# A change to a kernel

A Trainium2 kernel in Tile for eight cores. Each change is traced through the code before it is run; then its result is given, and at the end why.

## The inputs

From the reference program:

~~~python
kernel_name = 'mk_recurrent_d1_jaxref_r8_89405d'
_drawn_inputs = setup_float32
def setup_float32(seed: int=0):
    np.random.seed(seed)
    _w = jnp.asarray
    def _L0_attn_setup():
        import jax, jax.numpy as jnp
        import numpy as np
        D = 128
        H = 16
        DH = D // H
        key = jax.random.key(0)
        ks = jax.random.split(key, 7)
        s = 0.02
        return {'z': jax.random.normal(ks[0], (8, 128, D), dtype=jnp.float32), 'ln_w': jnp.ones((D,), dtype=jnp.float32), 'ln_b': jnp.zeros((D,), dtype=jnp.float32), 'W_qkv': jax.random.normal(ks[1], (D, 3 * D), dtype=jnp.float32) * s, 'b_qkv': jnp.zeros((3 * D,), dtype=jnp.float32), 'W_proj': jax.random.normal(ks[2], (D, D), dtype=jnp.float32) * s, 'b_proj': jnp.zeros((D,), dtype=jnp.float32)}
    _L0_attn_in = _L0_attn_setup()
    def _L0_ffn_setup():
        import jax, jax.numpy as jnp
        import numpy as np
        from jax import lax
        D = 128
        H = 512
        E = 8
        TOPK = 2
        key = jax.random.key(0)
        ks = jax.random.split(key, 7)
        s = 0.02
        return {'x': jax.random.normal(ks[0], (2, 256, D), dtype=jnp.float32), 'W1': jax.random.normal(ks[1], (E, D, H), dtype=jnp.float32) * s, 'b1': jnp.zeros((E, H), dtype=jnp.float32), 'W2': jax.random.normal(ks[2], (E, H, D), dtype=jnp.float32) * s, 'b2': jnp.zeros((E, D), dtype=jnp.float32), 'Wr': jax.random.normal(ks[3], (D, E), dtype=jnp.float32) * s, 'br': jnp.zeros((E,), dtype=jnp.float32)}
    _L0_ffn_in = _L0_ffn_setup()
    _d = {'L0_attn_z': _L0_attn_in['z'], 'L0_attn_ln_w': _L0_attn_in['ln_w'], 'L0_attn_ln_b': _L0_attn_in['ln_b'], 'L0_attn_W_qkv': _L0_attn_in['W_qkv'], 'L0_attn_b_qkv': _L0_attn_in['b_qkv'], 'L0_attn_W_proj': _L0_attn_in['W_proj'], 'L0_attn_b_proj': _L0_attn_in['b_proj'], 'L0_ffn_W1': _L0_ffn_in['W1'], 'L0_ffn_b1': _L0_ffn_in['b1'], 'L0_ffn_W2': _L0_ffn_in['W2'], 'L0_ffn_b2': _L0_ffn_in['b2'], 'L0_ffn_Wr': _L0_ffn_in['Wr'], 'L0_ffn_br': _L0_ffn_in['br']}
    _x0 = _d['L0_attn_z']
    _d['L0_attn_z'] = jax.random.normal(jax.random.fold_in(jax.random.key(0), 1), (4, 1024, 128), dtype=_x0.dtype)
    del _x0
    return _d
def setup_float32(seed=0):
    import zlib
    import numpy as np
    out = dict(_drawn_inputs(seed))
    spreads = {'L0_attn_ln_w': (1.0, 0.6),
     'L0_attn_ln_b': (0.0, 0.8),
     'L0_attn_b_qkv': (0.0, 0.8),
     'L0_attn_b_proj': (0.0, 0.8),
     'L0_ffn_b1': (0.0, 0.8),
     'L0_ffn_b2': (0.0, 0.1),
     'L0_ffn_br': (0.0, 0.1)}
    factors = {'L0_attn_W_qkv': 8.0, 'L0_attn_W_proj': 8.0, 'L0_ffn_W1': 2.961, 'L0_ffn_W2': 2.671}
    for name, (base, spread) in spreads.items():
        noise = np.random.default_rng([zlib.crc32(name.encode()), seed]).standard_normal(out[name].shape)
        drawn = base * np.exp(spread * noise) if base else spread * noise
        out[name] = jnp.asarray(drawn.astype(out[name].dtype))
    for name, factor in factors.items():
        out[name] = (out[name] * factor).astype(out[name].dtype)
    return out
def setup_inputs():
    return {k: jnp.asarray(v).astype(jnp.bfloat16) for k, v in setup_float32(0).items()}
~~~

## The kernel

This version passes the check below. Parts that the changes do not touch are left out, as marked.

~~~python
import math
from contextlib import ExitStack
import concourse.bass as bass
import concourse.tile as tile
from concourse import mybir
from concourse.libnrt import (
    PhysicalAddress,
    get_dma_mask_from_physical,
    logical_to_physical_core_id,
)
FP32 = mybir.dt.float32
BF16 = mybir.dt.bfloat16
# ... lines 13 to 16 left out
AX = mybir.AxisListType
P = 128
D = 128
H = 16
DH = 8
E = 8
HID = 512
EPS = 1e-5
LOG2E = 1.4426950408889634
QSCALE = 128.0 * LOG2E / math.sqrt(DH)
EXP_SCALE = math.log(2.0) / 128.0
EXP_STEPS = (0, 43, 85)
EXP_W = (331 / 1024, 259.5 / 1024, 206 / 1024)
EXP_BIAS = 127 * 128
DEN_LO = 1e-30
DEN_HI = 1e30
def input_shard_spec():
    return {"L0_attn_z": (("core_a", "core_b"), None, None)}
def kernel(tc, ins, outs):
# ... lines 36 to 51 stand in the diff
    w1raw = const.tile([P, E, HID], BF16, name="w1raw")
    w1last = const.tile([P, E, HID], BF16, name="w1last")
    w1 = const.tile([P, E, HID], BF16, name="w1")
    w2 = const.tile([P, E, 4, D], BF16, name="w2")
    wqkv = const.tile([P, 3 * D], BF16, name="wqkv")
    wp = const.tile([P, D], BF16, name="wp")
    wr = const.tile([P, E], BF16, name="wr")
    b2 = const.tile([E, D], BF16, name="b2")
# ... lines 60 to 62 left out
    bqk = const.tile([1, 2 * D], BF16, name="bqk")
    bpb = const.tile([P, D], BF16, name="bpb")
    brb = const.tile([P, E], BF16, name="brb")
    W1 = ins["L0_ffn_W1"]
    W2 = ins["L0_ffn_W2"]
    row = lambda ap: ap.rearrange("(o c) -> o c", o=1)
    col = lambda ap: ap.rearrange("(p o) -> p o", o=1)
    nc.sync.dma_start(out=xall[:, 0:4, :], in_=z[0, bass.ds(off_own, 512), :].rearrange("(p n) d -> p n d", n=4))
    nc.sync.dma_start(out=xall[:, 4:8, :], in_=z[0, bass.ds(off_oth, 512), :].rearrange("(p n) d -> p n d", n=4))
    def load_w1(eng, e0, e1):
# ... lines 73 to 198 stand in the diff
    wts = const.tile([P, 4, E], FP32, name="wts")
    wtb = const.tile([P, 4, E], BF16, name="wtb")
    wT = const.tile([E, 512], BF16, name="wT")
    yacc = const.tile([P, 4, D], FP32, name="yacc")
    qp = const.tile([P, 4, 2, 512], BF16, name="qp")
    kp = const.tile([P, 4, 1024], BF16, name="kp")
    w1v = w1[:].rearrange("p e (h c) -> p e c h", c=4)
    def zn_half(hf):
        tp = transpose4(zp, hf * 4)
        nc.vector.tensor_scalar(out=znT[:, hf * 512:(hf + 1) * 512], in0=tp[:], scalar1=lnw32[:, 0:1],
                                scalar2=lnw32[:, 1:2], op0=ALU.mult, op1=ALU.add)
    def router():
        rps = psA.tile([P, 5, E], FP32, name="rps", tag="av")
        for n in range(4):
# ... lines 213 to 224 stand in the diff
        msk = work.tile([P, 4, E], FP32, name="msk", tag="msk")
        nc.vector.tensor_tensor(out=msk[:], in0=lg[:], in1=top8[:, :, 1:2].broadcast_to([P, 4, E]), op=ALU.is_ge)
        nc.vector.tensor_sub(lg[:], lg[:], top8[:, :, 0:1].broadcast_to([P, 4, E]))
        th = work.tile([P, 4, E], FP32, name="th", tag="th")
        nc.scalar.activation(th[:], lg[:], ACT.Tanh, scale=0.5)
        dn = work.tile([P, 4, E], FP32, name="dn", tag="dn")
        nc.vector.tensor_scalar(out=dn[:], in0=th[:], scalar1=-1.0, scalar2=1.0, op0=ALU.mult, op1=ALU.add)
        nc.vector.reciprocal(dn[:], dn[:])
        nc.vector.scalar_tensor_tensor(out=lg[:], in0=th[:], scalar=1.0, in1=dn[:], op0=ALU.add, op1=ALU.mult)
        nc.vector.tensor_mul(lg[:], lg[:], msk[:])
        rsum = work.tile([P, 4], FP32, name="rsum", tag="rsum")
        nc.vector.tensor_reduce(out=rsum[:], in_=lg[:], axis=AX.X, op=ALU.add)
        nc.vector.reciprocal(rsum[:], rsum[:])
        nc.vector.tensor_mul(wts[:], lg[:], rsum[:].rearrange("p (n o) -> p n o", o=1).broadcast_to([P, 4, E]))
        nc.vector.tensor_copy(wtb[:], wts[:])
        tp2 = psA.tile([E, 512], BF16, name="tp2", tag="av")
        for n in range(4):
            nc.tensor.transpose(tp2[:, n * P:(n + 1) * P], wtb[:, n, :], ident)
        nc.vector.tensor_copy(wT[:], tp2[:])
        yps = psA.tile([P, 4, D], FP32, name="yps", tag="av")
        for n in range(4):
            nc.tensor.matmul(yps[:, n, :], lhsT=wT[:, n * P:(n + 1) * P], rhs=b2[:], start=(n == 0), stop=True,
                             skip_group_check=True)
        nc.vector.tensor_copy(yacc[:], yps[:])
    def qk_bias():
        bcol_ps = psA.tile([P, 8], FP32, name="bcol_ps", tag="av")
        for i, (bp_) in enumerate((bqp, bkp)):
            for g in range(4):
                nc.tensor.matmul(bcol_ps[:, i * 4 + g:i * 4 + g + 1], lhsT=bp_[:, g].rearrange("p j r -> p (j r)"),
                                 rhs=one[:], start=True, stop=True)
        nc.vector.tensor_copy(bcol[:], bcol_ps[:])
# ... lines 256 to 261 stand in the diff
                c = self.cp * 2 + ci
                sl = self.ps[:, ci * 512:(ci + 1) * 512]
                nc.tensor.matmul(sl, lhsT=w1v[:, self.e, c, :], rhs=xnT[:], start=True, stop=True)
        def act(self):
            ht = htp.tile([P, 1024], BF16, name="ht", tag="ht")
            nc.scalar.activation(ht[:], self.ps[:], ACT.Gelu)
            self.hts[self.cp] = ht
        def use(self):
            if self.cp == 0:
                return
            e, hts = self.e, self.hts
            yps = psA.tile([P, 4, D], FP32, name="yps", tag="av")
            for n in range(4):
                for c in range(4):
                    nc.tensor.matmul(yps[:, n, :],
# ... lines 277 to 285 stand in the diff
        def fill(self):
            self.ps = psS.tile([P, 1024], FP32, name="kps", tag="S")
            for i in range(2):
                nc.tensor.matmul(self.ps[:, i * 512:(i + 1) * 512], lhsT=wkp[:, self.g].rearrange("p j r -> p (j r)"),
                                 rhs=znT[:, i * 512:(i + 1) * 512], start=True, stop=True)
        def act(self):
            nc.vector.tensor_scalar(out=kp[:, self.g, :], in0=self.ps[:], scalar1=bcol[:, 4 + self.g:5 + self.g],
# ... lines 293 to 311 stand in the diff
            for c in range(8):
                nc.tensor.matmul(self.ps[:, c * P:(c + 1) * P], lhsT=znT[:, c * P:(c + 1) * P],
                                 rhs=wqkv[:, 256:384], start=(c % 4 == 0), stop=True, skip_group_check=True)
# ... lines 315 to 328 stand in the diff
        def jobs(self, qb, on_dve=()):
            return [ExpJob(self, qb, g, cp, hp, (g * 8 + cp * 2 + hp) in on_dve)
                    for g in range(4) for cp in range(4) for hp in range(2)]
    class ExpJob:
        def __init__(self, att, qb, g, cp, hp, dve):
            self.att, self.qb, self.g, self.cp, self.hp, self.dve = att, qb, g, cp, hp, dve
            self.lag = 3 if dve else 0
        def fill(self):
            self.ps = psS.tile([P, 2, 2, 256], FP32, name="S", tag="S")
            for ci in range(2):
                c = self.cp * 2 + ci
                for jj in range(2):
                    r = 64 * jj
                    nc.tensor.matmul(self.ps[:, jj, ci, :], lhsT=kp[r:r + 64, self.g, c * P:(c + 1) * P],
                                     rhs=self.att.qt[r:r + 64, self.g, self.hp, self.qb * 256:(self.qb + 1) * 256],
                                     start=True, stop=True)
        def act(self):
            if self.dve:
                u = utp.tile([P, 3, 2, 2, 256], I16, name="u", tag="u")
                nc.vector.tensor_scalar(out=u[:, 0], in0=self.ps[:], scalar1=EXP_BIAS, scalar2=0.0, op0=ALU.add,
                                        op1=ALU.max)
# ... lines 350 to 356 stand in the diff
                self.terms = [(vaug, pt)]
        def use(self):
            att, cp, hp, g = self.att, self.cp, self.hp, self.g
            key = (self.qb, g)
            start = key not in att.av
            if start:
                att.av[key] = psA.tile([P, 2, 256], FP32, name="av", tag="av")
                att.left[key] = 8
            av = att.av[key]
            for t, (v, p) in enumerate(self.terms):
                for jj in range(2):
                    h = g * 4 + jj * 2 + hp
                    for ci in range(2):
                        r = 32 * (jj * 2 + ci)
                        nc.tensor.matmul(av[r:r + 32, hp, :], lhsT=v[:, cp * 2 + ci, h, :], rhs=p[:, jj, ci, :],
# ... lines 372 to 396 stand in the diff
        for k in range(min(3, n)):
            jobs[k].fill()
        for k in range(0, n + 6, 2):
            for m in (k, k + 1):
# ... lines 401 to 498 stand in the diff
            for g in range(4):
                for j in range(4):
                    r = 32 * j
                    sp = psS.tile([P, 1024], FP32, name="sp", tag="S")
                    for i in range(2):
                        nc.tensor.matmul(sp[:, i * 512:(i + 1) * 512], lhsT=qp[r:r + 8, g, j % 2, n * P:(n + 1) * P],
                                         rhs=kp[r:r + 8, g, i * 512:(i + 1) * 512], start=True, stop=True)
                    mx = work.tile([P, 1], FP32, name="mx", tag="mx")
                    nc.vector.tensor_reduce(out=mx[:], in_=sp[:], axis=AX.X, op=ALU.max)
                    nc.vector.tensor_scalar(out=smax[:, n, g, r + 8:r + 9], in0=mx[:], scalar1=-1.0, scalar2=None,
                                            op0=ALU.mult)
        for g in range(4):
            tp = psA.tile([P, 512], BF16, name="tp", tag="av")
            for n in range(4):
                nc.tensor.transpose(tp[:, n * P:(n + 1) * P], smax[:, n, g, :], ident)
# ... lines 514 to 543 stand in the diff
~~~

## The check

Each version is built for the chip and then run in the instruction-level simulator with its race detector on. The run must end, and the outputs must be finite and agree with the reference within bounds. A version can fail by a data race, a semaphore race, a deadlock, NaN or inf, wrong values, a read of memory that it has not written, or a refusal by the build. The simulator fills memory that was never written with NaN and refuses most reads of bytes that still belong to an earlier tile. Tile gives a tile its slot at its first write; tiles of one tag take their slots in the order in which the code first writes them, while other ready work may be reordered; a deadlock over slots is found when the kernel is built.

## Change 1, to the kernel above

~~~diff
--- before.py
+++ after.py
@@ -36,16 +36,20 @@
     nc = tc.nc
     out = outs[0]
     z = ins["L0_attn_z"]
+    ET = mybir.EngineType
     pid = nc.sync.partition_id()
     half = nc.sync.snap(pid % 2)
     off_own = half * 512
     off_oth = 512 - half * 512
     ctx = ExitStack()
+    order_ctx = ExitStack()
+    order_ctx.enter_context(tc.manual_schedule(engines={ET.PE, ET.Activation, ET.DVE, ET.Pool}))
     const = ctx.enter_context(tc.tile_pool(name="const", bufs=1))
     work = ctx.enter_context(tc.tile_pool(name="work", bufs=2))
     ptp = ctx.enter_context(tc.tile_pool(name="ptp", bufs=6))
     utp = ctx.enter_context(tc.tile_pool(name="utp", bufs=4))
-    htp = ctx.enter_context(tc.tile_pool(name="htp", bufs=6))
+    ywp = ctx.enter_context(tc.tile_pool(name="ywp", bufs=4))
+    htp = ctx.enter_context(tc.tile_pool(name="htp", bufs=10))
     psS = ctx.enter_context(tc.tile_pool(name="psS", bufs=3, space=bass.MemoryType.PSUM))
     psA = ctx.enter_context(tc.tile_pool(name="psA", bufs=2, space=bass.MemoryType.PSUM))
     xall = const.tile([P, 8, D], BF16, name="xall")
@@ -73,126 +77,124 @@
         eng.dma_start(out=w1raw[:, e0:e1, :], in_=W1[e0:e1].rearrange("e d h -> d e h"))
         eng.dma_start(out=w1last[0:127, e0:e1, :],
                       in_=W1[e0:e1, 127, :].rearrange("(o e) h -> o e h", o=1).broadcast_to([127, e1 - e0, HID]))
-    load_w1(nc.scalar, 0, 2)
-    nc.scalar.dma_start(out=w1[127:128], in_=ins["L0_ffn_b1"].rearrange("(o e) h -> o e h", o=1))
+    nc.scalar.preload_act_table(ACT.Sqrt)
     nc.scalar.dma_start(out=lnw[:], in_=col(ins["L0_attn_ln_w"]))
     nc.scalar.dma_start(out=lnb[:], in_=col(ins["L0_attn_ln_b"]))
+    load_w1(nc.scalar, 0, 2)
+    nc.sync.dma_start(out=w1[127:128], in_=ins["L0_ffn_b1"].rearrange("(o e) h -> o e h", o=1))
     nc.sync.dma_start(out=wqkv[:], in_=ins["L0_attn_W_qkv"][:, :])
     nc.sync.dma_start(out=wr[:], in_=ins["L0_ffn_Wr"][:, :])
+    nc.sync.dma_start(out=bqk[:], in_=row(ins["L0_attn_b_qkv"][0:2 * D]))
     nc.sync.dma_start(out=brb[:], in_=row(ins["L0_ffn_br"]).broadcast_to([P, E]))
-    nc.sync.dma_start(out=bqk[:], in_=row(ins["L0_attn_b_qkv"][0:2 * D]))
     load_w1(nc.sync, 2, 5)
     nc.sync.dma_start(out=w2[:, 0:4], in_=W2[0:4].rearrange("e (p c) d -> p e c d", c=4))
+    nc.sync.dma_start(out=b2[:], in_=ins["L0_ffn_b2"][:, :])
     load_w1(nc.sync, 5, 8)
-    nc.sync.dma_start(out=b2[:], in_=ins["L0_ffn_b2"][:, :])
     nc.sync.dma_start(out=w2[:, 4:8], in_=W2[4:8].rearrange("e (p c) d -> p e c d", c=4))
     nc.sync.dma_start(out=wp[:], in_=ins["L0_attn_W_proj"][:, :])
     nc.sync.dma_start(out=bv[:], in_=col(ins["L0_attn_b_qkv"][2 * D:3 * D]))
     nc.sync.dma_start(out=bpb[:], in_=row(ins["L0_attn_b_proj"]).broadcast_to([P, D]))
-    identf = const.tile([P, 64], FP32, name="identf")
-    ident = identf[:].bitcast(BF16)
-    nc.gpsimd.memset(identf[:], 0.0)
+    def zeros(shape, name):
+        n = math.prod(shape[1:])
+        t = const.tile([shape[0], n // 2], FP32, name=name)
+        nc.gpsimd.memset(t[:], 0.0)
+        return t[:].bitcast(BF16)
+    warm = const.tile([P, 512], BF16, name="warm")
+    nc.vector.memset(warm[:], 0.0)
+    ident = zeros([P, P], "ident")
     nc.gpsimd.affine_select(out=ident, in_=ident, compare_op=ALU.not_equal, fill=1.0,
                             base=0, pattern=[[-1, P]], channel_multiplier=1)
-    wqpf = const.tile([P, 256], FP32, name="wqpf")
-    wkpf = const.tile([P, 256], FP32, name="wkpf")
-    nc.gpsimd.memset(wqpf[:], 0.0)
-    nc.gpsimd.memset(wkpf[:], 0.0)
-    wqp = wqpf[:].bitcast(BF16).rearrange("p (g j r) -> p g j r", g=4, j=4)
-    wkp = wkpf[:].bitcast(BF16).rearrange("p (g j r) -> p g j r", g=4, j=4)
-    bqp = const.tile([1, 4, 4, 32], BF16, name="bqp")
-    bkp = const.tile([1, 4, 4, 32], BF16, name="bkp")
-    nc.gpsimd.memset(bqp[:], 0.0)
-    nc.gpsimd.memset(bkp[:], 0.0)
+    xn = const.tile([P, 4, D], BF16, name="xn")
+    nc.gpsimd.memset(xn[:, :, 127:128], 1.0)
+    mhalf = const.tile([P, 4], FP32, name="mhalf")
+    nc.gpsimd.memset(mhalf[:], -0.5)
+    wqp = zeros([P, 512], "wqp").rearrange("p (g j r) -> p g j r", g=4, j=4)
+    wkp = zeros([P, 512], "wkp").rearrange("p (g j r) -> p g j r", g=4, j=4)
+    bqp = zeros([1, 512], "bqp").rearrange("p (g j r) -> p g j r", g=4, j=4)
+    bkp = zeros([1, 512], "bkp").rearrange("p (g j r) -> p g j r", g=4, j=4)
     nc.gpsimd.memset(bkp[:, :, :, 8:9], 1.0)
     one = const.tile([1, 1], BF16, name="one")
     nc.gpsimd.memset(one[:], 1.0)
     onesb = const.tile([P, P], BF16, name="onesb")
     nc.gpsimd.memset(onesb[:], 1.0)
-    nc.gpsimd.tensor_copy(wqp[:, :, :, 0:8], wqkv[:, 0:128].rearrange("p (g j r) -> p g j r", g=4, j=4))
-    nc.gpsimd.tensor_copy(wkp[:, :, :, 0:8], wqkv[:, 128:256].rearrange("p (g j r) -> p g j r", g=4, j=4))
-    nc.gpsimd.tensor_copy(bqp[:, :, :, 0:8], bqk[:, 0:128].rearrange("p (g j r) -> p g j r", g=4, j=4))
-    nc.gpsimd.tensor_copy(bkp[:, :, :, 0:8], bqk[:, 128:256].rearrange("p (g j r) -> p g j r", g=4, j=4))
-    vaugs = []
-    for i, w in enumerate((1.0,) + EXP_W):
-        vaugf = const.tile([P, 8 * H * 16], FP32, name=f"vaugf{i}")
-        va = vaugf[:].bitcast(BF16).rearrange("p (c h r) -> p c h r", c=8, h=H)
-        vaugs.append((vaugf, va))
-    vaug = vaugs[0][1]
-    nc.gpsimd.memset(vaugs[0][0][:], 0.0)
-    nc.gpsimd.memset(vaug[:, :, :, 8:9], 1.0)
-    self_ = const.tile([P, 64], FP32, name="self_")
-    sel = self_[:].bitcast(BF16)
-    nc.gpsimd.memset(self_[:], 0.0)
+    sel = zeros([P, P], "sel")
     for j in range(4):
         nc.gpsimd.memset(sel[32 * j:32 * j + 8, 32 * j + 8:32 * j + 9], -0.5)
     qmask = const.tile([P, 2], FP32, name="qmask")
     nc.gpsimd.memset(qmask[:], 0.0)
     for j in range(4):
-        nc.gpsimd.memset(qmask[32 * j:32 * j + 32, j % 2:j % 2 + 1], QSCALE)
+        nc.gpsimd.memset(qmask[32 * j:32 * j + 32, j % 2:j % 2 + 1], 1.0)
     sel18 = const.tile([P, 2, 9], BF16, name="sel18")
     idq = ident.rearrange("p (jj ci r) -> p jj ci r", jj=2, ci=2)
     nc.gpsimd.tensor_add(sel18[:], idq[:, :, 0, 0:9], idq[:, :, 1, 0:9])
-    xn = const.tile([P, 4, D], BF16, name="xn")
+    vaugs = [zeros([P, 8 * H * 32], "vaug0").rearrange("p (c h r) -> p c h r", c=8, h=H)]
+    vaug = vaugs[0]
+    nc.gpsimd.memset(vaug[:, :, :, 8:9], 1.0)
     zp = const.tile([P, 8, D], BF16, name="zp")
     xnT = const.tile([P, 512], BF16, name="xnT")
     xT = const.tile([P, 512], BF16, name="xT")
     znT = const.tile([P, 1024], BF16, name="znT")
     lnw32 = const.tile([P, 2], FP32, name="lnw32")
     rst = const.tile([P, 2, 8], FP32, name="rst")
-    mean = const.tile([P, 8], FP32, name="mean")
-    def ln_stats(hf):
-        bn = work.tile([P, 4, 6], FP32, name="bn", tag="bn")
-        for n in range(4):
-            nc.vector.bn_stats(out=bn[:, n, :], in_=xall[:, hf * 4 + n, :])
-        m = mean[:, hf * 4:hf * 4 + 4]
-        dif = work.tile([P, 4], FP32, name="dif", tag="dif")
-        m2 = work.tile([P, 4], FP32, name="m2", tag="m2")
-        var = work.tile([P, 4], FP32, name="var", tag="var")
-        vv = work.tile([P, 2, 4], FP32, name="vv", tag="vv")
-        nc.vector.tensor_sub(dif[:], bn[:, :, 1], bn[:, :, 4])
-        nc.vector.tensor_add(m2[:], bn[:, :, 2], bn[:, :, 5])
-        nc.vector.scalar_tensor_tensor(out=dif[:], in0=dif[:], scalar=0.25, in1=dif[:], op0=ALU.mult, op1=ALU.mult)
-        nc.vector.scalar_tensor_tensor(out=var[:], in0=m2[:], scalar=1.0 / D, in1=dif[:], op0=ALU.mult, op1=ALU.add)
-        nc.vector.tensor_scalar(out=vv[:, 0, :], in0=var[:], scalar1=EPS, scalar2=None, op0=ALU.add)
-        nc.vector.tensor_scalar(out=vv[:, 1, :], in0=var[:], scalar1=1.0 + EPS, scalar2=EPS * EPS, op0=ALU.mult,
-                                op1=ALU.add)
-        sq = work.tile([P, 2, 4], FP32, name="sq", tag="sq")
-        nc.scalar.activation(sq[:], vv[:], ACT.Sqrt)
-        nc.vector.tensor_add(m, bn[:, :, 1], bn[:, :, 4])
-        nc.vector.tensor_scalar(out=m, in0=m, scalar1=0.5, scalar2=None, op0=ALU.mult)
-        return sq
-    def ln_recip(hf, sq):
-        nc.vector.reciprocal(rst[:, :, hf * 4:hf * 4 + 4], sq[:])
-    nc.gpsimd.memset(xn[:, :, 127:128], 1.0)
+    mv = const.tile([P, 8, 2], FP32, name="mv")
+    vv = const.tile([P, 2, 8], FP32, name="vv")
+    mean = mv[:, :, 0]
+    bn = const.tile([P, 8, 6], FP32, name="bn")
+    sq = const.tile([P, 2, 4], FP32, name="sq")
+    def stats(n0, n1):
+        for n in range(n0, n1):
+            nc.vector.bn_stats(out=bn[:, n, :], in_=xall[:, n, :])
+    def aggr(n0, n1):
+        for n in range(n0, n1):
+            nc.vector.bn_aggr(out=mv[:, n, :], in_=bn[:, n, :])
+        nc.vector.tensor_scalar(out=vv[:, 0, n0:n1], in0=mv[:, n0:n1, 1], scalar1=EPS, scalar2=None, op0=ALU.add)
+        nc.vector.tensor_scalar(out=vv[:, 1, n0:n1], in0=mv[:, n0:n1, 1], scalar1=1.0 + EPS, scalar2=EPS * EPS,
+                                op0=ALU.mult, op1=ALU.add)
     def w1_less_last(eng, e0, e1):
         eng.tensor_sub(w1[0:127, e0:e1, :], w1raw[0:127, e0:e1, :], w1last[0:127, e0:e1, :])
-    def apply(dst, i, n):
-        nc.vector.tensor_scalar(out=dst[:, n, :], in0=xall[:, n, :], scalar1=mean[:, n:n + 1],
-                                scalar2=rst[:, i, n:n + 1], op0=ALU.subtract, op1=ALU.mult)
+    def apply(n):
+        nc.vector.tensor_scalar(out=zp[:, n, :], in0=xall[:, n, :], scalar1=mv[:, n, 0:1],
+                                scalar2=rst[:, 1, n:n + 1], op0=ALU.subtract, op1=ALU.mult)
     def transpose4(src, n0):
         tp = psA.tile([P, 512], BF16, name="tp", tag="av")
         for n in range(4):
             nc.tensor.transpose(tp[:, n * P:(n + 1) * P], src[:, n0 + n, :], ident)
         return tp
-    sq0 = ln_stats(0)
-    ln_recip(0, sq0)
+    def warm_up(n):
+        ps = psS.tile([P, 512], FP32, name="wps", tag="S")
+        for _ in range(n):
+            nc.tensor.matmul(ps[:], lhsT=warm[:, 0:P], rhs=warm[:], start=True, stop=True)
+    warm_up(6)
+    tpx = transpose4(xall, 0)
+    warm_up(7)
+    stats(0, 4)
+    aggr(0, 4)
+    nc.scalar.activation(sq[:], vv[:, :, 0:4], ACT.Sqrt)
+    nc.scalar.preload_act_table(ACT.Gelu)
+    stats(4, 6)
+    nc.vector.reciprocal(rst[:, :, 0:4], sq[:])
     for n in range(4):
-        nc.vector.tensor_scalar(out=xn[:, n, 0:127], in0=xall[:, n, 0:127], scalar1=mean[:, n:n + 1],
+        nc.vector.tensor_scalar(out=xn[:, n, 0:127], in0=xall[:, n, 0:127], scalar1=mv[:, n, 0:1],
                                 scalar2=rst[:, 0, n:n + 1], op0=ALU.subtract, op1=ALU.mult)
+    tp = transpose4(xn, 0)
     w1_less_last(nc.vector, 0, 1)
-    for e in range(1, E):
-        w1_less_last(nc.gpsimd, e, e + 1)
-    sq1 = ln_stats(1)
-    tp = transpose4(xn, 0)
     nc.vector.tensor_copy(xnT[:], tp[:])
-    tpx = transpose4(xall, 0)
-    ln_recip(1, sq1)
+    stats(6, 8)
+    aggr(4, 8)
+    nc.gpsimd.tensor_tensor(out=rst[:, 1, 4:8], in0=vv[:, 1, 4:8], in1=mhalf[:], op=ALU.pow)
     for n in range(4):
-        apply(zp, 1, n)
-    nc.vector.tensor_copy(xT[:], tpx[:])
+        apply(n)
     nc.vector.tensor_copy(lnw32[:, 0:1], lnw[:])
     nc.vector.tensor_copy(lnw32[:, 1:2], lnb[:])
+    w1_less_last(nc.vector, 1, 2)
+    for e in range(2, E):
+        w1_less_last(nc.gpsimd, e, e + 1)
+    nc.gpsimd.tensor_copy(wqp[:, :, :, 0:8], wqkv[:, 0:128].rearrange("p (g j r) -> p g j r", g=4, j=4))
+    nc.gpsimd.tensor_copy(wkp[:, :, :, 0:8], wqkv[:, 128:256].rearrange("p (g j r) -> p g j r", g=4, j=4))
+    nc.gpsimd.tensor_copy(bqp[:, :, :, 0:8], bqk[:, 0:128].rearrange("p (g j r) -> p g j r", g=4, j=4))
+    nc.gpsimd.tensor_copy(bkp[:, :, :, 0:8], bqk[:, 128:256].rearrange("p (g j r) -> p g j r", g=4, j=4))
+    for i in range(len(EXP_W)):
+        vaugs.append(zeros([P, 8 * H * 32], f"vaug{i + 1}").rearrange("p (c h r) -> p c h r", c=8, h=H))
     bcol = const.tile([P, 8], FP32, name="bcol")
     swr = const.tile([P, E], FP32, name="swr")
     lg = const.tile([P, 4, E], FP32, name="lg")
@@ -213,12 +215,12 @@
             nc.tensor.matmul(rps[:, n, :], lhsT=xT[:, n * P:(n + 1) * P], rhs=wr[:], start=True, stop=True)
         nc.tensor.matmul(rps[:, 4, :], lhsT=onesb[:], rhs=wr[:], start=True, stop=True)
         nc.vector.tensor_copy(swr[:], rps[:, 4, :])
-        for n in range(4):
-            nc.vector.tensor_scalar(out=lg[:, n, :], in0=swr[:], scalar1=mean[:, n:n + 1], scalar2=None, op0=ALU.mult)
+        per_tok = lambda ap: ap.broadcast_to([P, 4, E])
+        per_exp = lambda t: t[:].rearrange("p (o e) -> p o e", o=1).broadcast_to([P, 4, E])
+        nc.vector.tensor_mul(lg[:], per_exp(swr), per_tok(mv[:, 0:4, 0:1]))
         nc.vector.tensor_sub(lg[:], rps[:, 0:4, :], lg[:])
-        for n in range(4):
-            nc.vector.scalar_tensor_tensor(out=lg[:, n, :], in0=lg[:, n, :], scalar=rst[:, 0, n:n + 1], in1=brb[:],
-                                           op0=ALU.mult, op1=ALU.add)
+        nc.vector.tensor_mul(lg[:], lg[:], per_tok(rst[:, 0, 0:4].rearrange("p (n o) -> p n o", o=1)))
+        nc.vector.tensor_add(lg[:], lg[:], per_exp(brb))
         top8 = work.tile([P, 4, 8], FP32, name="top8", tag="top8")
         for n in range(4):
             nc.vector.max(out=top8[:, n, :], in_=lg[:, n, :])
@@ -256,6 +258,7 @@
     class Gelu:
         def __init__(self, e, cp, hts):
             self.e, self.cp, self.hts = e, cp, hts
+            self.lag = 5 if e == 0 else 1
         def fill(self):
             self.ps = psS.tile([P, 1024], FP32, name="hp", tag="S")
             for ci in range(2):
@@ -277,9 +280,9 @@
                                      lhsT=hts[c // 2][:, (c % 2) * 512 + n * P:(c % 2) * 512 + (n + 1) * P],
                                      rhs=w2[:, e, c, :], start=(n == 0 and c == 0), stop=(c == 3),
                                      skip_group_check=True)
-            for n in range(4):
-                nc.vector.scalar_tensor_tensor(out=yacc[:, n, :], in0=yps[:, n, :], scalar=wts[:, n, e:e + 1],
-                                               in1=yacc[:, n, :], op0=ALU.mult, op1=ALU.add)
+            yw = ywp.tile([P, 4, D], FP32, name="yw", tag="yw")
+            nc.vector.tensor_mul(yw[:], yps[:], wts[:, :, e:e + 1].broadcast_to([P, 4, D]))
+            nc.gpsimd.tensor_add(yacc[:], yacc[:], yw[:])
     class KJob:
         def __init__(self, g):
             self.g = g
@@ -293,19 +296,35 @@
                                     scalar2=None, op0=ALU.add)
         def use(self):
             pass
-    class QJob(KJob):
+    class QJob:
+        def __init__(self, g0):
+            self.g0 = g0
         def fill(self):
             self.ps = psS.tile([P, 1024], FP32, name="qps", tag="S")
-            nc.tensor.matmul(self.ps[:, 0:512], lhsT=wqp[:, self.g].rearrange("p j r -> p (j r)"), rhs=znT[:, 0:512],
-                             start=True, stop=False, skip_group_check=True)
-        def act(self):
-            g, ps = self.g, self.ps
-            qs = work.tile([P, 512], BF16, name="qs", tag="qs")
-            nc.scalar.activation(qs[:], ps[:, 0:512], ACT.Square, bias=bcol[:, g:g + 1])
-            nc.tensor.matmul(ps[:, 0:512], lhsT=sel, rhs=qs[:], start=False, stop=True, skip_group_check=True)
-            for hp in range(2):
-                nc.vector.tensor_scalar(out=qp[:, g, hp, :], in0=ps[:, 0:512], scalar1=bcol[:, g:g + 1],
-                                        scalar2=qmask[:, hp:hp + 1], op0=ALU.add, op1=ALU.mult)
+            for i in range(2):
+                nc.tensor.matmul(self.ps[:, i * 512:(i + 1) * 512],
+                                 lhsT=wqp[:, self.g0 + i].rearrange("p j r -> p (j r)"), rhs=znT[:, 0:512],
+                                 start=True, stop=False, skip_group_check=True)
+        def act(self):
+            self.qs = []
+            for i in range(2):
+                g = self.g0 + i
+                qs = work.tile([P, 512], BF16, name="qs", tag="qs")
+                nc.scalar.activation(qs[:], self.ps[:, i * 512:(i + 1) * 512], ACT.Square, bias=bcol[:, g:g + 1])
+                self.qs.append(qs)
+        def post(self):
+            for i in range(2):
+                g = self.g0 + i
+                sl = self.ps[:, i * 512:(i + 1) * 512]
+                nc.tensor.matmul(sl, lhsT=sel, rhs=self.qs[i][:], start=False, stop=True, skip_group_check=True)
+                qf = work.tile([P, 512], BF16, name="qf", tag="qf")
+                nc.vector.tensor_scalar(out=qf[:], in0=sl, scalar1=bcol[:, g:g + 1], scalar2=QSCALE,
+                                        op0=ALU.add, op1=ALU.mult)
+                for hp in range(2):
+                    nc.gpsimd.tensor_scalar(out=qp[:, g, hp, :], in0=qf[:], scalar1=qmask[:, hp:hp + 1], scalar2=1.0,
+                                            op0=ALU.mult, op1=ALU.mult)
+        def use(self):
+            pass
     class VJob:
         def fill(self):
             self.ps = psS.tile([P, 1024], FP32, name="vps", tag="S")
@@ -315,14 +334,13 @@
         def act(self):
             nc.vector.tensor_copy(vaug[:, :, :, 0:8], self.ps[:].rearrange("p (c h r) -> p c h r", c=8, h=H))
             for i, w in enumerate(EXP_W):
-                nc.gpsimd.memset(vaugs[i + 1][0][:], 0.0)
-                nc.gpsimd.tensor_scalar(out=vaugs[i + 1][1][:, :, :, 0:9], in0=vaug[:, :, :, 0:9], scalar1=w, scalar2=1.0,
+                nc.gpsimd.tensor_scalar(out=vaugs[i + 1][:, :, :, 0:9], in0=vaug[:, :, :, 0:9], scalar1=w, scalar2=1.0,
                                         op0=ALU.mult, op1=ALU.mult)
         def use(self):
             pass
     class Att:
-        def __init__(self, qt, dst):
-            self.qt, self.dst = qt, dst
+        def __init__(self, qt, rden):
+            self.qt, self.rden = qt, rden
             self.av = {}
             self.left = {}
             self.ot = const.tile([P, 4, 2, 256], BF16, name="ot", tag="ot")
@@ -350,7 +368,7 @@
                 for i in range(1, 3):
                     nc.vector.tensor_scalar(out=u[:, i], in0=u[:, 0], scalar1=float(EXP_STEPS[i]), scalar2=None,
                                             op0=ALU.add)
-                self.terms = [(vaugs[i + 1][1], u[:, i].bitcast(BF16)) for i in range(3)]
+                self.terms = [(vaugs[i + 1], u[:, i].bitcast(BF16)) for i in range(3)]
             else:
                 pt = ptp.tile([P, 2, 2, 256], BF16, name="pt", tag="pt")
                 nc.scalar.activation(pt[:], self.ps[:], ACT.Exp, scale=EXP_SCALE)
@@ -372,25 +390,58 @@
                                          start=(start and t == 0), stop=True, skip_group_check=True)
             att.left[key] -= 1
             if att.left[key] == 0:
-                nc.vector.tensor_copy(att.ot[:, g], av[:])
+                if self.qb == 1 and g == 3:
+                    nc.scalar.copy(att.ot[:, g, 0], av[:, 0])
+                    nc.vector.tensor_copy(att.ot[:, g, 1], av[:, 1])
+                else:
+                    nc.vector.tensor_copy(att.ot[:, g], av[:])
     class SumJob:
         def __init__(self, att, qb):
             self.att, self.qb = att, qb
-        def fill(self):
+            self.started = False
+        def alloc(self):
             self.ps = psS.tile([P, 2, H, 9], FP32, name="os", tag="S")
-            first = True
+        def sums(self, gs):
             for n in range(2):
-                for g in range(4):
+                for g in gs:
                     for hp in range(2):
                         nc.tensor.matmul(self.ps[:, n, g * 4 + hp:g * 4 + hp + 3:2, :],
                                          lhsT=self.att.ot[:, g, hp, n * P:(n + 1) * P],
-                                         rhs=sel18[:].rearrange("p h r -> p (h r)"), start=first, stop=True,
+                                         rhs=sel18[:].rearrange("p h r -> p (h r)"), start=not self.started, stop=True,
                                          skip_group_check=True)
-                        first = False
-        def act(self):
-            nc.vector.tensor_copy(self.att.dst[:, self.qb * 2:self.qb * 2 + 2], self.ps[:])
+                        self.started = True
+        def fill(self):
+            self.alloc()
+            self.sums(range(4))
+        def act(self):
+            rd = self.att.rden
+            n0 = self.qb * 2
+            nc.vector.reciprocal(rd[:, n0:n0 + 2, :], self.ps[:, :, :, 8])
+            self.on = work.tile([P, 2, D], BF16, name="on", tag="on")
+            for n in range(2):
+                nc.vector.tensor_tensor(out=self.on[:, n].rearrange("p (h r) -> p h r", h=H), in0=self.ps[:, n, :, 0:8],
+                                        in1=rd[:, n0 + n].rearrange("p (h o) -> p h o", o=1).broadcast_to([P, H, 8]),
+                                        op=ALU.mult)
         def use(self):
             pass
+        def turn(self):
+            self.tp = psA.tile([P, 256], BF16, name="tp", tag="av")
+            self.onT = work.tile([P, 256], BF16, name="onT", tag="onT")
+            for n in range(2):
+                nc.tensor.transpose(self.tp[:, n * P:(n + 1) * P], self.on[:, n, :], ident)
+        def project(self, eng):
+            for n in range(2):
+                sl = slice(n * P, (n + 1) * P)
+                (nc.scalar.copy if eng == "act" else nc.vector.tensor_copy)(self.onT[:, sl], self.tp[:, sl])
+            self.fps = psA.tile([P, 2, D], FP32, name="fps", tag="av")
+            for n in range(2):
+                nc.tensor.matmul(self.fps[:, n, :], lhsT=self.onT[:, n * P:(n + 1) * P], rhs=wp[:], start=(n == 0),
+                                 stop=True, skip_group_check=True)
+        def combine(self):
+            tmp = work.tile([P, 2, D], FP32, name="tmp", tag="tmp")
+            s = slice(self.qb * 2, self.qb * 2 + 2)
+            nc.vector.tensor_mul(tmp[:], self.fps[:], gate[:, s])
+            nc.vector.tensor_add(mine[:, s], tmp[:], base[:, s])
     def run(jobs):
         n = len(jobs)
         late = []
@@ -401,98 +452,93 @@
                 if m < n:
                     jobs[m].act()
                     late.append((m + getattr(jobs[m], "lag", 0), jobs[m]))
-            for m in (k + 3, k + 4):
-                if m < n:
-                    jobs[m].fill()
+            for m in (k, k + 1):
+                if m < n and hasattr(jobs[m], "post"):
+                    jobs[m].post()
+                if m + 3 < n:
+                    jobs[m + 3].fill()
             for m, job in [x for x in late if x[0] <= k]:
                 job.use()
             late = [x for x in late if x[0] > k]
         assert not late
     class Do:
-        def __init__(self, *fns):
-            self.fns = fns
+        def __init__(self, *fns, early=False):
+            self.fns, self.early = fns, early
         def fill(self):
             pass
         def act(self):
-            pass
-        def use(self):
-            for f in self.fns:
+            for f in self.fns if self.early else ():
+                f()
+        def use(self):
+            for f in () if self.early else self.fns:
                 f()
     crow = const.tile([P, D], FP32, name="crow")
     gate = const.tile([P, 4, D], FP32, name="gate")
     base = const.tile([P, 4, D], FP32, name="base")
-    def gate_base():
+    nm = const.tile([P, 4], FP32, name="nm")
+    mine = const.tile([P, 4, D], BF16, name="mine")
+    def make_crow():
         cps = psA.tile([P, D], FP32, name="cps", tag="av")
         nc.tensor.matmul(cps[:], lhsT=bv[:].broadcast_to([P, P]), rhs=wp[:], start=True, stop=True)
         nc.vector.tensor_add(crow[:], cps[:], bpb[:])
+    def make_gate():
         nc.scalar.activation(gate[:], yacc[:], ACT.Tanh, scale=0.5)
-        nc.vector.scalar_tensor_tensor(out=gate[:], in0=gate[:], scalar=1.0, in1=yacc[:], op0=ALU.add, op1=ALU.mult)
-        nc.vector.tensor_scalar(out=gate[:], in0=gate[:], scalar1=0.5, scalar2=None, op0=ALU.mult)
-        for n in range(4):
-            nc.vector.tensor_scalar(out=base[:, n, :], in0=xall[:, n, :], scalar1=mean[:, n:n + 1],
-                                    scalar2=rst[:, 0, n:n + 1], op0=ALU.subtract, op1=ALU.mult)
-            nc.vector.tensor_add(base[:, n, :], base[:, n, :], crow[:])
-        nc.vector.tensor_mul(base[:], base[:], gate[:])
-        nc.vector.tensor_add(base[:], base[:], xall[:, 0:4, :])
-    osum = const.tile([P, 4, H, 9], FP32, name="osum")
-    mine = const.tile([P, 4, D], BF16, name="mine")
-    def finish(dst, qb):
-        s = slice(qb * 2, qb * 2 + 2)
-        rden = work.tile([P, 2, H], FP32, name="rden", tag="rden")
-        on = work.tile([P, 2, D], BF16, name="on", tag="on")
-        onT = work.tile([P, 256], BF16, name="onT", tag="onT")
-        tmp = work.tile([P, 2, D], FP32, name="tmp", tag="tmp")
-        nc.vector.reciprocal(rden[:], dst[:, s, :, 8])
-        nc.vector.tensor_tensor(out=on[:].rearrange("p n (h r) -> p n h r", h=H), in0=dst[:, s, :, 0:8],
-                                in1=rden[:].rearrange("p n (h o) -> p n h o", o=1).broadcast_to([P, 2, H, 8]),
-                                op=ALU.mult)
-        tp = psA.tile([P, 256], BF16, name="tp", tag="av")
-        for n in range(2):
-            nc.tensor.transpose(tp[:, n * P:(n + 1) * P], on[:, n, :], ident)
-        nc.vector.tensor_copy(onT[:], tp[:])
-        fps = psA.tile([P, 2, D], FP32, name="fps", tag="av")
-        for n in range(2):
-            nc.tensor.matmul(fps[:, n, :], lhsT=onT[:, n * P:(n + 1) * P], rhs=wp[:], start=(n == 0), stop=True,
-                             skip_group_check=True)
-        nc.vector.tensor_mul(tmp[:], fps[:], gate[:, s])
-        nc.vector.tensor_add(mine[:, s], tmp[:], base[:, s])
-    att = Att(qp, osum)
+        nc.gpsimd.tensor_scalar(out=gate[:], in0=gate[:], scalar1=0.5, scalar2=0.5, op0=ALU.mult, op1=ALU.add)
+        nc.gpsimd.tensor_mul(gate[:], gate[:], yacc[:])
+        nc.vector.scalar_tensor_tensor(out=nm[:], in0=mv[:, 0:4, 0], scalar=-1.0, in1=rst[:, 0, 0:4], op0=ALU.mult,
+                                       op1=ALU.mult)
+        for n in range(4):
+            nc.gpsimd.tensor_scalar(out=base[:, n, :], in0=xall[:, n, :], scalar1=rst[:, 0, n:n + 1],
+                                    scalar2=nm[:, n:n + 1], op0=ALU.mult, op1=ALU.add)
+        nc.gpsimd.tensor_add(base[:], base[:], crow[:].rearrange("p (o d) -> p o d", o=1).broadcast_to([P, 4, D]))
+        nc.gpsimd.tensor_mul(base[:], base[:], gate[:])
+        nc.gpsimd.tensor_add(base[:], base[:], xall[:, 0:4, :])
+    rden = const.tile([P, 4, H], FP32, name="rden")
+    att = Att(qp, rden)
     gelus = [Gelu(e, cp, hts) for e, hts in enumerate([{} for _ in range(E)]) for cp in range(2)]
-    zn_half(0)
-    for n in range(4, 8):
-        apply(zp, 1, n)
-    zn_half(1)
-    qk_bias()
-    order = gelus[0:1] + [Do(router)] + gelus[1:4] + [VJob()] + gelus[4:6]
-    for g in range(4):
-        order += [KJob(g), gelus[6 + g * 2], QJob(g), gelus[7 + g * 2]]
-    order += gelus[14:]
-    on_dve = [k for k in range(32) if k % 3 == 2]
+    def zn0():
+        nc.vector.tensor_copy(xT[:], tpx[:])
+        zn_half(0)
+    def zn1():
+        for n in range(4, 8):
+            apply(n)
+        zn_half(1)
+        qk_bias()
+    order = [gelus[0], Do(zn0, early=True), gelus[1], Do(zn1, early=True), gelus[2], Do(router, early=True), gelus[3], gelus[4], VJob(), gelus[5], KJob(0),
+             gelus[6], gelus[7], QJob(0), gelus[8], gelus[9], KJob(1), gelus[10], KJob(2), gelus[11], QJob(2),
+             gelus[12], gelus[13], KJob(3), gelus[14], gelus[15], Do(make_crow)]
+    on_dve = [k for k in range(32) if k % 10 in (2, 5, 8)]
     e0 = att.jobs(0, on_dve)
     e1 = att.jobs(1, on_dve)
-    order += e0[:6] + [Do(gate_base)] + e0[6:]
-    order += e1[:9] + [SumJob(att, 0)] + e1[9:13] + [Do(lambda: finish(osum, 0))] + e1[13:]
+    s0 = SumJob(att, 0)
+    s1 = SumJob(att, 1)
+    order += e0[:3] + [Do(make_gate)] + e0[3:]
+    order += e1[:8] + [s0] + e1[8:10] + [Do(s0.turn)] + e1[10:12] + [Do(lambda: s0.project("dve"))]
+    order += e1[12:13] + [Do(s0.combine)] + e1[13:30] + [Do(s1.alloc, lambda: s1.sums(range(3)))] + e1[30:]
     run(order)
-    run([SumJob(att, 1)])
-    finish(osum, 1)
-    bad = const.tile([P, 1], FP32, name="bad")
-    ok = const.tile([P, 4, H], FP32, name="ok")
-    ok2 = const.tile([P, 4, H], FP32, name="ok2")
-    nc.vector.tensor_scalar(out=ok[:], in0=osum[:, :, :, 8], scalar1=DEN_LO, scalar2=None, op0=ALU.is_ge)
-    nc.vector.tensor_scalar(out=ok2[:], in0=osum[:, :, :, 8], scalar1=DEN_HI, scalar2=None, op0=ALU.is_le)
-    nc.vector.tensor_mul(ok[:], ok[:], ok2[:])
-    nc.vector.tensor_reduce(out=bad[:], in_=ok[:].rearrange("p n h -> p (n h)"), axis=AX.X, op=ALU.min)
+    s1.sums([3])
+    s1.act()
+    s1.turn()
+    s1.project("act")
+    ok = const.tile([P, 4 * H], FP32, name="ok")
+    rsmall = rden[:].rearrange("p n h -> p (n h)")
+    nbadp = const.tile([P, 1], FP32, name="nbadp")
+    nc.vector.tensor_scalar(out=ok[:], in0=rsmall, scalar1=1.0 / DEN_HI, scalar2=None, op0=ALU.is_ge)
+    nc.vector.scalar_tensor_tensor(out=ok[:], in0=rsmall, scalar=1.0 / DEN_LO, in1=ok[:], op0=ALU.is_le, op1=ALU.mult)
+    nc.vector.tensor_reduce(out=nbadp[:], in_=ok[:], axis=AX.X, op=ALU.min)
     badb = const.tile([P, 1], BF16, name="badb")
-    nc.vector.tensor_scalar(out=badb[:], in0=bad[:], scalar1=-1.0, scalar2=1.0, op0=ALU.mult, op1=ALU.add)
-    bps = psA.tile([1, 1], FP32, name="bps", tag="av")
+    nc.vector.tensor_scalar(out=badb[:], in0=nbadp[:], scalar1=-1.0, scalar2=1.0, op0=ALU.mult, op1=ALU.add)
+    bps = psS.tile([1, 1], FP32, name="bps", tag="S")
     nc.tensor.matmul(bps[:], lhsT=badb[:], rhs=onesb[:, 0:1], start=True, stop=True)
+    s1.combine()
     badi = const.tile([1, 1], I32, name="badi")
     nc.vector.tensor_copy(badi[:], bps[:])
-    nbad = nc.values_load(badi[:], min_val=0, max_val=P)
+    order_ctx.close()
+    nbad = nc.values_load(badi[:], engines=[ET.PE, ET.Activation, ET.DVE], min_val=0, max_val=P)
     with tc.If(nbad != 0):
         smax = const.tile([P, 4, 4, P], BF16, name="smax")
         qm = const.tile([P, 4, 2, 512], BF16, name="qm")
-        osum2 = const.tile([P, 4, H, 9], FP32, name="osum2")
+        rden2 = const.tile([P, 4, H], FP32, name="rden2")
         nc.vector.memset(smax[:], 0.0)
         nc.vector.memset(qm[:], 0.0)
         for n in range(4):
@@ -514,30 +560,37 @@
             for j in range(4):
                 nc.vector.tensor_copy(qm[32 * j:32 * j + 32, g, j % 2], tp[32 * j:32 * j + 32])
                 nc.vector.tensor_copy(qm[32 * j:32 * j + 8, g, j % 2], qp[32 * j:32 * j + 8, g, j % 2])
-        att2 = Att(qm, osum2)
+        att2 = Att(qm, rden2)
         for qb in range(2):
             run(att2.jobs(qb))
-            run([SumJob(att2, qb)])
-            finish(osum2, qb)
-    every = const.tile([P, 7, 4, D], BF16, name="every")
-    with tc.collective(replica_groups=[list(range(8))], shared_outs=[every[:]], sems=1) as cc:
-        for arm in tc.SwitchCoreId([mybir.EngineType.Pool], n=256):
+            s2 = SumJob(att2, qb)
+            s2.fill()
+            s2.act()
+            s2.turn()
+            s2.project("dve")
+            s2.combine()
+    every = [const.tile([P, 7, 2, D], BF16, name=f"every{i}") for i in range(2)]
+    with tc.collective(replica_groups=[list(range(8))], shared_outs=[e[:] for e in every], sems=2) as cc:
+        for arm in tc.SwitchCoreId([ET.Pool], n=256):
             r = arm.logical % 8
             phys = logical_to_physical_core_id(arm.logical - r, arm.node_id_4, trn_type="TRN2")
             pa = PhysicalAddress.from_phys(phys)
             if r == 0:
-                cc.wait_entry_barrier(synchronizes=[every[:]])
-                cc.wait_inc(cc.sems[0], 7 * 8, acquire=[every[:]])
+                cc.wait_entry_barrier(synchronizes=[e[:] for e in every])
+                for i in range(2):
+                    cc.wait_inc(cc.sems[i], 7 * 8, acquire=[every[i][:]])
             else:
                 mask = get_dma_mask_from_physical(arm.pa.phys, phys)
                 m8 = 0
                 for b in range(16):
                     if mask >> b & 1 and bin(m8).count("1") < 8:
                         m8 |= 1 << b
-                cc.remote_dma(every[:, r - 1], mine[:], remote_sem=cc.sems[0], pid=pa.pnc, routing_id=pa.rid,
-                              dma_engine_mask=m8)
+                for i in range(2):
+                    cc.remote_dma(every[i][:, r - 1], mine[:, 2 * i:2 * i + 2], remote_sem=cc.sems[i], pid=pa.pnc,
+                                  routing_id=pa.rid, dma_engine_mask=m8)
     ov = out.rearrange("b s d -> (b s) d").rearrange("(r p n) d -> p r n d", r=8, p=P, n=4)
     with tc.If(nc.sync.snap(pid) == 0):
         nc.sync.dma_start(out=ov[:, 0], in_=mine[:])
-        nc.sync.dma_start(out=ov[:, 1:8], in_=every[:])
+        for i in range(2):
+            nc.sync.dma_start(out=ov[:, 1:8, 2 * i:2 * i + 2], in_=every[i][:])
     ctx.close()
~~~

### Trace

1. Hunks in order.
 - Pools: `manual_schedule` over PE, Activation, DVE, Pool; new `ywp` (4); `htp` 6 to 10.
 - Setup: DMA order, `zeros()` helper, `warm` tile, `bn_aggr`, Pool `pow`, `mv`/`vv`/`bn`/`sq` const tiles, `tpx` held on tag "av" into the job list.
 - Router: broadcasts over tokens and experts.
 - Gelu: `lag`, `yw`, Pool add into `yacc`.
 - QJob: two groups per tile, with `post`. VJob: `vaugs` cleared earlier.
 - Att/SumJob: `rden` replaces `osum`; `alloc`, `sums`, `turn`, `project`, `combine`.
 - `run`: `post`, then fill. `Do`: `early`. `make_gate` partly on Pool.
 - Tail: range check on `rden`, `values_load` on three engines, two `every` tiles and two semaphores.

2. Space, in bytes per partition.
 - Input and weight tiles: 37024 (lines 60 to 62 are left out; `lnw`, `lnb`, `bv` are counted as 96).
 - `warm` to `sel18`: 7072. `vaugs`: 4 x 8192 = 32768. `zp` to `sq`: 6592. `bcol` to `kp`: 19840.
 - `ot` 4096; `crow` to `rden` 5920; check tiles 352; `smax`, `qm`, `rden2` 12544; `every` 7168. Const total: 133376.
 - `work`: 4672 x 2 = 9344. `ptp` 12288, `utp` 24576, `ywp` 8192, `htp` 20480.
 - Sum: 208256. The Trainium skill's SBUF page gives about 208 KiB usable, so about 4600 bytes remain. PSUM: 3 x 2 banks + 2 = 8. It fits narrowly.

3. `zeros` names its variable `t` on every call. Do the tiles share one slot? It passes `name=name`; the old loop also kept several `vaugf` tiles alive under one variable with `name=f"vaugf{i}"`, so the name separates them. Widths: [P, 512] gives 256 fp32, bitcast to 512 bf16 = 4*4*32; vaug gives 2048 fp32 to 4096 bf16 = 8*16*32. Closed.

4. Statistics. `bn_aggr` writes mean and variance to `mv`; the old formula was the same population variance. `rst[:, :, 0:4]` comes from `sq`; `rst[:, 1, 4:8]` from `pow` with -0.5 on positive `vv`. `rst[:, 0, 4:8]` is never written; is it read? `apply` reads index 1; the `xn` normalisation, router, `nm` and `make_gate` read `rst[:, 0, 0:4]`. Not read.

5. With fixed engine order, a slot wait on a later instruction of the same engine would deadlock. Tag "av" first: `tpx` takes one slot, `tp` of `xn` the other; `tp` is freed by the `xnT` copy. The next "av" tile is in `zn_half(0)`, after `tensor_copy(xT[:], tpx[:])` in `zn0`. `early=True` runs that in act(1) at k=0. `qk_bias` (k=2) and `router` (k=4) each allocate one and drain it before the next.

6. Tag "S", three slots. The two `wps` tiles have only matmul accessors. At trip k, acts k and k+1 run, then post(k), fill(k+3), post(k+1), fill(k+4), with only k+2 outstanding. First trip: gelu0 acts, `zn0` runs, gelu2 fills at m=4. QJob(0) is job 13: at k=12, fill(15) takes gelu7's slot, then post(13) completes its tile, then fill(16) follows. QJob(2) is job 20: post(20) precedes fill(23). No fill needs a tile whose last reader comes later.

7. QJob accumulation: each `i` is 512 fp32, its own bank, so the second start does not clear the first. `Square` reads the partial, then `sel` adds with start=False. The PSUM page allows a synchronised read in mid group. `qs` and `qf` have two buffers. Scale then mask 0/1 gives the former `qp`, and Pool reads `qf` in SBUF.

8. Job numbers: 27 jobs (0 to 26) precede e0. e0[0..2] are 27 to 29, gate 30, e0[i] = i+28 from i=3, e1[0..7] = 60 to 67, s0 68, turn 71, project 74, combine 76, e1[i] = i+64 for i from 13 to 29, alloc 94, e1[30], e1[31] = 95, 96. KJob(3) acts at k=22; e0[0] fills at k=24, so `kp` and `qp` precede it.

9. Does a lagging DVE job create three live "av" tiles?
 - `yps` of gelu15 and `cps` both end at k=26; e0[0] is used at 28.
 - e0: g0 28 to 36; g1 38 to 46 (e0[15], job 43, used at 46); g2 44 to 54; g3 52 to 60. At most two.
 - At k=60 the late list uses e0[28] and e0[31] before e1[0].
 - e1: g0 60 to 68; g1 70 to 82; g2 80 to 90; g3 88 to 96.
 - `turn` at 72 and `project` at 74 meet only g1; `tp` is copied to `onT` before `fps` is written; `combine` at 76 frees `fps`, four steps before g2. Two slots suffice throughout.

10. `ot` is shared by both query blocks. s0 fills at k=64, after g3 ended at 60; qb=1 g0 overwrites at 68. `s1.sums(range(3))` at 94 follows g2 at 90; at that point only job 96 holds an unread "S" tile. `sums([3])` comes after the run. `started` leaves one start in the bank, 1152 bytes, so later columns find clear bits.

11. The last `av` is read by `nc.scalar.copy` and `nc.vector.tensor_copy` in one bank. The PSUM page calls even two reads a collision. Both are accesses to one tile, and Tile's bank tracker serialises two engines on a bank of one tensor. Fixed issue order does not remove those dependencies.

12. Buffers and Pool work: hidden tiles: gelu0 to gelu4 and their neighbours stay under ten despite lag 5. `yw` is freed by the Pool add, whose predecessors are all earlier in program order. At most about two `u` tiles live of four. No Pool instruction touches PSUM. `make_gate` gives (tanh+1)/2 times `yacc`, and `base` the same algebra as before.

13. Guard: `rden` in [1/DEN_HI, 1/DEN_LO] is the old interval inverted. The branch uses PE, ACT and DVE only, matching the three loaded engines. Exit: one remote DMA per semaphore, 7 senders x 8 engines = 56 each, `acquire` names each tile; [P,7,2,D] matches the two `ov` slices.

14. No fault was followed to a failure. The Trainium skill does not say whether Pool takes `pow` in a tensor-tensor operation or how `preload_act_table` is checked; with the thin space margin, these leave some risk of refusal. The riskiest new access is `tp`/`fps` on tag "av" amid the attention accumulators; `Do(s0.combine)` at job 76, before g2 opens at 80, closes it. The forecast is a pass.

Verdict before the run: it passes the check (chance of passing: 82 in 100).

### Result

The version passed the check.

## Why change 1 passed

A near version deadlocked:

~~~text
concourse.bass_interp.DeadlockException: Deadlock detected!
Tile av_1417 (needed by I-1418, InstMatmult from kernel.py::388) is waiting for a slot of tag 'av' (without tag= or offset=, a tile's tag is its name) of pool 'psA' (bufs=2); all of that tag's slots are held by av_1305, fps_1402.
If the tiles on a line above must be live at the same time, raise bufs= for their tag or give some of them another tag.
Core 0, ins I-1419, InstMatmult from kernel.py::388 deadlocked waiting for instruction I-1418, InstMatmult from kernel.py::388 to start in instruction I-1419
[cut]
~~~

From that version to this one (the hunks that bear on the fault; 4 others are left out):

~~~diff
--- before.py
+++ after.py
@@ -512,6 +514,6 @@
     s1 = SumJob(att, 1)
     order += e0[:3] + [Do(make_gate)] + e0[3:]
-    order += e1[:9] + [s0] + e1[9:12] + [Do(s0.turn)] + e1[12:15] + [Do(lambda: s0.project("dve"))]
-    order += e1[15:18] + [Do(s0.combine)] + e1[18:30] + [Do(s1.alloc, lambda: s1.sums(range(3)))] + e1[30:]
+    order += e1[:8] + [s0] + e1[8:10] + [Do(s0.turn)] + e1[10:12] + [Do(lambda: s0.project("dve"))]
+    order += e1[12:13] + [Do(s0.combine)] + e1[13:30] + [Do(s1.alloc, lambda: s1.sums(range(3)))] + e1[30:]
     run(order)
     s1.sums([3])
~~~

The easiest place to break is the two-slot tag `"av"` of `psA`, where the `fps` tile of `project` meets the accumulators of the second query block.

In the near version `project` is job 77 and `combine` job 81, so `fps` is written at k=78 and released only by the `combine` at k=82. The g1 accumulator also lives until k=82, because e1[15] is job 78 with lag 3. e1[16], job 79, opens the g2 accumulator at k=80. Two tiles are held and a third is wanted. Under `manual_schedule` the PE and DVE orders are fixed: g1's last matmuls stand on PE behind the waiting one, and `combine` stands on DVE behind the copy of g1's accumulator, so neither slot can be released. The message says this: `av_1417` waits, with slots held by `av_1305, fps_1402`; by the job count `av_1417` is g2 and `av_1305` is g1.

The passing version moves the jobs: `project` is 74 and `Do(s0.combine)` is 76, while g2 opens at k=80. `fps` is therefore free four steps earlier, and only g1 holds a slot. Before that, `tp` (k=72) gives way to `fps` at k=74 through the copies into `onT`.

The rule, all tiles of a tag that are live together need slots, comes from the message.

On a chip. No chip run of this version is shown, and a pass in the simulator leaves that open.

The trace in hindsight. Step 9 decided it: its windows (g1 70 to 82, g2 from 80, `fps` 74 to 76) recount correctly, and it names the job order that the near version lacked.

One false step. Step 5: "`qk_bias` (k=2) and `router` (k=4) each allocate one"; `router` allocates three on "av" (`rps`, `tp2`, `yps`), each drained before the next, so its conclusion stands.

Step 12 counts `ht` tiles but does not ask whether `wts` is written before the first Gelu use; the use at k=8 follows the router at k=4.

Step 2 rests partly on left-out lines for `lnw`, `lnb` and `bv`; its sum of 208256 recounts. The pass settles for the checker that space, `pow` on Pool and `preload_act_table` were accepted.

To carry over. When a change fixes engine order by hand, list per tag the step at which each tile is first written and last read, lags included, and check that no step needs more live tiles than `bufs`.
